# A change to a kernel

A Trainium2 kernel in raw Bass. Each change is traced through the code before it is run; then its result is given, and at the end why.

## The inputs

From the reference program:

~~~python
kernel_name = 'mk_macaron_d2_jaxref_r8_4ea749'
~~~

The reference program's inputs, by name, type and shape:

~~~text
L0_attn_x: float32 [8, 256, 128]
L0_attn_time_decay: float32 [128]
L0_attn_time_first: float32 [128]
L0_attn_W_tm: float32 [128, 384]
L0_attn_g1: float32 [128]
L0_attn_b1: float32 [128]
L0_attn_tmk: float32 [1, 1, 128]
L0_attn_tmv: float32 [1, 1, 128]
L0_attn_tmr: float32 [1, 1, 128]
L0_attn_W_cm: float32 [128, 512]
L0_attn_W_cp: float32 [512, 128]
L0_attn_g2: float32 [128]
L0_attn_b2: float32 [128]
L0_attn_cmk: float32 [1, 1, 128]
L0_attn_cmr: float32 [1, 1, 128]
L0_ffn_w_router: float32 [128, 8]
L0_ffn_fc1_w: float32 [8, 128, 256]
L0_ffn_fc2_w: float32 [8, 128, 128]
L0_ffn_gate_w: float32 [128, 256]
L0_ffn_up_w: float32 [128, 256]
L0_ffn_down_w: float32 [256, 128]
L1_attn_W_in: float32 [256, 128]
L1_attn_W_dt: float32 [16, 128]
L1_attn_b_dt: float32 [16]
L1_attn_W_B: float32 [1024, 128]
L1_attn_W_C: float32 [1024, 128]
L1_attn_W_out: float32 [128, 128]
L1_attn_A_log: float32 [16]
L1_ffn_w12: float32 [8, 256, 128]
L1_ffn_w3: float32 [8, 128, 128]
L1_ffn_shared_w1: float32 [512, 128]
L1_ffn_shared_w2: float32 [512, 128]
L1_ffn_shared_w3: float32 [128, 512]
L1_ffn_router_w: float32 [8, 128]
L1_ffn_expert_bias: float32 [8]
~~~

## The kernel

This version passes the check below. Parts that the changes do not touch are left out, as marked.

~~~python
from contextlib import ExitStack
import concourse.bass as bass
from concourse import mybir
ALU = mybir.AluOpType
ACT = mybir.ActivationFunctionType
AX = mybir.AxisListType
F32 = mybir.dt.float32
F32R = mybir.dt.float32r
BF16 = mybir.dt.bfloat16
U32 = mybir.dt.uint32
P = 128
BATCH, SEQ = 8, 256
TOKENS = BATCH * SEQ
TILES = TOKENS // P
BT = 4
BLK = BT * P
NBLK = TILES // BT
# ... lines 18 to 22 left out
        self.sem = sem
        self.base = 0
    def at(self, value):
        least = value if isinstance(value, int) else value.min_val
        assert least + self.base > 0
        return value + self.base
# ... lines 29 to 44 left out
    def load(self, sp, some=slice(None)):
# ... lines 46 to 61 left out
def three_pass(pe, out, weights, moving, start, stop):
    pe.matmul(out, weights[0], moving[0], start=start, stop=False)
    pe.matmul(out, weights[0], moving[1], start=False, stop=False)
    return pe.matmul(out, weights[1], moving[0], start=False, stop=stop)
# ... lines 66 to 69 left out
def ffn_stream(nc, tag, counts, spare, sb, ps, x, xt, consts, kinds, gate_dram, norm, loads=(), splits=(), out_dram=None, entry=None, begun=0, tail=None, heads=None, opening=None):
# ... lines 71 to 96 left out
        S, U = kind(n).shared, kind(n).units
# ... lines 98 to 119 left out
    with ExitStack() as ctx:
# ... lines 121 to 146 left out
        ps_t, ps_l = entry["banks"] if entry else [ctx.enter_context(ps(f"{tag}_ps_{n}", [P, BLK], F32)) for n in "tl"]
# ... lines 148 to 154 left out
        def by_tile(bank):
            return bank[:].rearrange("p (t h) -> p t h", h=HEADS)
# ... lines 157 to 159 left out
        def _(pe):
# ... lines 161 to 163 left out
            def up(n, u):
# ... lines 165 to 171 left out
                three_pass(pe, ps_a[:, u % 2], [t[:, unit(n, u), 0] for t in w.up], xs, True, True).then_inc(c["a"].sem, 1)
                pe.wait_ge(c["p1"].sem, c["p1"].at(g - 1))
                three_pass(pe, ps_b[:, u % 2], [t[:, unit(n, u), 1] for t in w.up], xs, True, True).then_inc(c["b"].sem, 1)
# ... lines 175 to 183 left out
            def turn_x(n):
# ... lines 185 to 190 left out
                last.then_inc(c["xt"].sem, 1)
            def route(n):
# ... lines 193 to 195 left out
                three_pass(pe, ps_l[0:EXPERTS, :], [t[:] for t in kind(n).w.router], xs, True, True).then_inc(c["lg"].sem, 1)
# ... lines 197 to 286 left out
        def _(act):
# ... lines 288 to 300 left out
            def high_x(n):
                act.wait_ge(c["xt"].sem, c["xt"].at(n + 1))
                nc.scalar.copy(xhi[:, cols(n)], ps_t[:]).then_inc(c["xhi"].sem, 1)
            def take_logits(n):
                act.wait_ge(c["lg"].sem, c["lg"].at(n + 1))
                nc.scalar.copy(logits_t[:], ps_l[0:EXPERTS, :]).then_inc(c["lgs"].sem, 1)
# ... lines 307 to 386 left out
        def _(dve):
# ... lines 388 to 416 left out
            def normal(n):
                dve.wait_ge(c["moments"].sem, c["moments"].at(n + 1))
                dve.wait_ge(c["rstd"].sem, c["rstd"].at(n + 1))
                dve.wait_ge(c["xt"].sem, c["xt"].at(n))
# ... lines 421 to 429 left out
            def choose(n):
# ... lines 431 to 433 left out
                else:
# ... lines 435 to 438 left out
                    nc.vector.tensor_tensor(key[:], score[:], kind(n).bias[:].unsqueeze(1).broadcast_to([P, BT, EXPERTS]),
# ... lines 440 to 451 left out
                nc.vector.tensor_tensor(hot[:], rank[:].unsqueeze(1).broadcast_to([P, 2, BT, EXPERTS]),
                                        topi[:, :, 0:2].rearrange("p j k -> p k j").unsqueeze(3).broadcast_to(
                                            [P, 2, BT, EXPERTS]), ALU.is_equal).then_inc(c["hot"].sem, 1)
            def add_out(n):
                dve.wait_ge(c["ot"].sem, c["ot"].at(n + 1))
                xb = x[:, bass.ts(n % NBLK, BT)]
                nc.vector.scalar_tensor_tensor(out=xb, in0=ps_o[:].rearrange("p (j c) -> p j c", j=BT), scalar=0.5,
                                               in1=xb, op0=ALU.mult, op1=ALU.add).then_inc(c["out"].sem, 1)
            def body(n):
                U = kind(n).units
                for p in range(U):
# ... lines 463 to 477 left out
                        measure(n + 3)
                    if heads and n == BLOCKS - 1:
                        if p == 5:
                            measure(BLOCKS + 2)
                        if p == 8:
# ... lines 483 to 489 stand in the diff
                            low_x(BLOCKS + 2)
                            heads.step_sizes(dve, 0, 0, BT)
                            heads.split_sums(dve, 0, 0, BT)
                    if heads and (n, p) == (BLOCKS - 2, 9):
                        heads.masks(dve)
# ... lines 495 to 502 left out
            def next_stage(n, p):
                if (n, p) in NEXT_STATS:
                    next_stats(NEXT_STATS[n, p])
                if (n, p) == (TAIL - 1, 2):
                    prepare_vectors(nc, dve, c, entry["vec"])
                if (n, p) == (TAIL, 0):
                    prepare_diagonals(nc, dve, c, entry["vec"], consts, entry)
# ... lines 510 to 638 left out
        def _(sp):
            def rows(n, between=None):
                part = n % NBLK
                sp.wait_ge(c["gts"].sem, c["gts"].at(n + 1))
                sp.dma_start(gate_dram[bass.ts(part, EXPERTS * BT)], gates_t[:]).then_inc(c["stored"].sem, 16)
                sp.wait_ge(c["stored"].sem, c["stored"].at(n * 16 + 16))
                sp.sem_inc(c["store"].sem, 1)
                for e in range(EXPERTS):
# ... lines 647 to 652 left out
                    sp.dma_start(gate_row[:, e % ROWS], source.broadcast_to([P, BLK])).then_inc(c[f"row{e % ROWS}"].sem, 16)
            def store(n):
                if out_dram is None or n < BLOCKS - NBLK:
                    return
                some = bass.ts(n % NBLK, BT)
                sp.wait_ge(c["out"].sem, c["out"].at(n + 1))
                sp.dma_start(out_dram[:, some], x[:, some]).then_inc(c["io"].sem, 16)
            if opening:
                own, source, vectors = opening
                def take(k, some):
                    sp.dma_start(x[:, some], source[:, some]).then_inc(c[f"x{k}"].sem, 16)
# ... lines 664 to 702 left out
        last = nc.vector.bn_stats(entry["stats"][:, j], x[:, j])
# ... lines 704 to 706 left out
        last = nc.vector.bn_aggr(entry["mom"][:, j], entry["stats"][:, j])
    return last
def scale_norms(nc, pool, c, consts, entry, m):
    G = nc.gpsimd
    some = slice(BT * m, BT * (m + 1))
# ... lines 712 to 720 left out
    G.tensor_tensor(r[:, 5:7], r[:, 2:4], r[:, 4:5].broadcast_to([P, 2, BT]), ALU.mult).then_inc(c["r_rs"].sem, 1)
# ... lines 722 to 725 left out
        last = nc.scalar.activation(entry[dst][m][:, j], x[:, m * BT + j], ACT.Identity, bias=r[:, bias, j:j + 1],
                                    scale=r[:, scale, j:j + 1])
# ... lines 728 to 737 left out
    V = nc.vector
    dve.wait_ge(c["rw_raw"].sem, c["rw_raw"].at(v["landed"]))
    for dst, src in (("omk", "tmk"), ("omv", "tmv"), ("omr", "tmr"), ("omck", "cmk"), ("omcr", "cmr")):
        last = V.tensor_scalar(v[dst], v[src], -1.0, 1.0, ALU.mult, ALU.add)
# ... lines 742 to 748 left out
    V = nc.vector
# ... lines 750 to 753 left out
def rwkv_phase(nc, counts, spare, sb, ps, x, xt, consts, w, v, entry, norm):
# ... lines 755 to 759 left out
    with ExitStack() as ctx:
# ... lines 761 to 770 left out
        sums, aa = (tiles(n, [P, 1 + BLK]) for n in ("sums", "aa"))
# ... lines 772 to 792 left out
        def _(pe):
# ... lines 794 to 819 left out
                pe.wait_ge(c["r_g"].sem, c["r_g"].at(m + 1))
# ... lines 821 to 843 left out
            def turn_out(m):
                h = m % 2
                pe.wait_ge(c["r_gate"].sem, c["r_gate"].at(m + 1))
                for j in range(BT):
                    b, s = j // 2, j % 2
                    part = grown[2][:, bass.ts(j, P)]
# ... lines 850 to 852 left out
            def head_turn(m):
# ... lines 854 to 857 left out
                last.then_inc(c["xt"].sem, 1)
# ... lines 859 to 927 left out
        def _(act):
            A = nc.scalar.activation
# ... lines 930 to 942 left out
            def take_z(m):
# ... lines 944 to 947 left out
                A(zf[h][:], val_bank(m)[:], ACT.Identity, bias=v["b1"], scale=v["g1"]).then_inc(c["r_zf"].sem, 1)
            def decays(m):
                h = m % 2
                act.wait_ge(c["r_low"].sem, c["r_low"].at(m + 1))
                A(t1[h][:], t1[h][:], ACT.Exp)
                A(t2[h][:], t2[h][:], ACT.Exp, scale=-1.0).then_inc(c["r_d"].sem, 1)
            def logs(m):
                h = m % 2
                act.wait_ge(c["r_S"].sem, c["r_S"].at(m + 1))
                A(sums[h][:, 1:1 + BLK], sums[h][:, 1:1 + BLK], ACT.Ln).then_inc(c["r_ln"].sem, 1)
            def factors(m):
# ... lines 959 to 961 left out
                A(t2[h][:], t2[h][:], ACT.Exp, scale=-1.0).then_inc(c["r_e"].sem, 1)
            def thresh(m):
# ... lines 964 to 967 left out
                A(th[h][:], gam[h][:], ACT.Tanh, bias=v["nuwh"], scale=0.5).then_inc(c["r_th"].sem, 1)
            def receive(m):
# ... lines 970 to 973 left out
                A(gate_of(m), mixed[4][:], ACT.Tanh, scale=0.5).then_inc(c["r_tr"].sem, 1)
            def shifted_k(m):
# ... lines 976 to 979 left out
                A(seqs(xpk[h][:]), prev(x2[h]), ACT.Copy, scale=v["omck"]).then_inc(c["r_xk"].sem, 1)
            def shifted_r(m):
# ... lines 982 to 985 left out
                A(seqs(xpr[h][:]), prev(x2[h]), ACT.Copy, scale=v["omcr"]).then_inc(c["r_xr"].sem, 1)
# ... lines 987 to 995 left out
            def take_z2(m):
# ... lines 997 to 1001 left out
                A(zf2[h][:], val_bank(m)[:], ACT.Identity, bias=v["b2"], scale=v["g2"]).then_inc(c["r_zf2"].sem, 1)
            def receive2(m):
                h = m % 2
                act.wait_ge(c["r_rr"].sem, c["r_rr"].at(m + 1))
                A(xpr[h][:], xpr[h][:], ACT.Tanh, scale=0.5).then_inc(c["r_tr2"].sem, 1)
            def head_high(m):
                act.wait_ge(c["xt"].sem, c["xt"].at(m + 1))
                nc.scalar.copy(xt[0][:, bass.ts(m, BLK)], mixed[4][:]).then_inc(c["xhi"].sem, 1)
# ... lines 1010 to 1062 left out
        def _(dve):
# ... lines 1064 to 1081 left out
                                       op0=ALU.add, op1=ALU.subtract).then_inc(c["r_g"].sem, 1)
            def parts(m):
                h = m % 2
                dve.wait_ge(c["r_g"].sem, c["r_g"].at(m + 1))
                V.tensor_scalar(t1[h][:], gam[h][:], 0.0, None, ALU.min)
                V.tensor_scalar(t2[h][:], gam[h][:], 0.0, None, ALU.max).then_inc(c["r_low"].sem, 1)
            def total(m):
                h = m % 2
                dve.wait_ge(c["r_d"].sem, c["r_d"].at(m + 1))
                V.tensor_tensor_scan(sums[h][:, 1:1 + BLK], t1[h][:], t2[h][:], 0.0, ALU.mult, ALU.add).then_inc(c["r_S"].sem, 1)
            def lead2(m):
                h = m % 2
                dve.wait_ge(c["r_ln"].sem, c["r_ln"].at(m + 1))
                V.tensor_tensor(gam[h][:], gam[h][:], sums[h][:, 0:BLK], ALU.add).then_inc(c["r_g2"].sem, 1)
# ... lines 1096 to 1200 left out
            def head_low(m):
                dve.wait_ge(c["xhi"].sem, c["xhi"].at(m + 1))
                some = bass.ts(m, BLK)
                V.tensor_tensor(xt[1][:, some], mixed[4][:], xt[0][:, some].bitcast(F32), ALU.subtract).then_inc(c["xlo"].sem, 1)
# ... lines 1205 to 1355 left out
HEADS, STATE, HEAD_DIM = 16, 64, 8
MAMBA_SEMS = ("m_pu m_first m_th m_st m_mom m_c m_rs m_tok m_t m_xh m_xl m_pj m_u m_na m_ex m_ln m_dt m_dA m_dh m_dl m_zs m_sum m_ee "
              "m_bc m_bh m_mask m_grid m_cut m_rest m_wide m_C m_H m_T m_mv m_D m_cap m_E m_CB m_off m_read m_xp m_xd m_Y m_yc m_sel m_yo m_yb m_yt m_yT m_yh m_yl m_ow "
              "m_out m_sl").split()
SPENT = (RWKV_SEMS + [None] * len(MAMBA_SEMS))[:len(MAMBA_SEMS)]
class MambaHead:
    def __init__(self, sb, nc, counts, w_dt, vec, u, xt, ident):
        self.nc, self.c, self.w_dt, self.vec, self.u, self.xt, self.ident = nc, counts, w_dt, vec, u, xt, ident
        self.exp_a = sb("mb_expa", [P, HEADS], F32)
        self.na = sb("mb_na", [P, TILES, HEADS], F32)
        self.grid = sb("mb_grid", [P, TILES, HEADS], F32)
        self.cut = sb("mb_cut", [P, 2, TILES * HEADS], F32)
        self.cut_p = [sb("mb_cut" + p, [P, 2, TILES * HEADS], F32R) for p in ("hi", "lo")]
        self.gt_f, self.le_f, self.later = (sb("mb_" + n, [P, P], F32) for n in ("gt_f", "le_f", "later"))
        self.gt, self.le = (sb("mb_" + n, [P, P], F32R) for n in ("gt", "le"))
        self.odd, self.even, self.minus_odd, self.minus_low = (sb("mb_" + n, [P, 1], F32)
                                                               for n in ("odd", "even", "minus_odd", "minus_low"))
        self.own = sb("mb_own", [P, 4], F32)
    def steps(self, pe, a, b, bank):
# ... lines 1375 to 1388 stand in the diff
        if part == 0:
            A(self.exp_a[:], self.vec["a_log"][:], ACT.Exp)
        A(some, some, ACT.Exp).then_inc(c["m_ex"].sem, 1)
        act.wait_ge(c["m_ex"].sem, c["m_ex"].at(part + 1))
        A(some, some, ACT.Ln, bias=1.0).then_inc(c["m_ln"].sem, 1)
    def step_sizes(self, dve, part, a, b):
        c, V, u, na = self.c, self.nc.vector, self.u[:, a:b], self.na[:, a:b]
        dve.wait_ge(c["m_ln"].sem, c["m_ln"].at(part + 1))
        V.scalar_tensor_tensor(out=u, in0=u, scalar=0.0, in1=na, op0=ALU.max, op1=ALU.add).then_inc(c["m_dt"].sem, 1)
        dve.wait_ge(c["m_dt"].sem, c["m_dt"].at(part + 1))
        V.scalar_tensor_tensor(out=na, in0=u, scalar=-1.0, in1=self.exp_a[:].unsqueeze(1).broadcast_to([P, b - a, HEADS]),
                               op0=ALU.mult, op1=ALU.mult).then_inc(c["m_dA"].sem, 1)
    def split_sums(self, dve, part, a, b):
        c, V = self.c, self.nc.vector
        FLOOR, GRID = -128.0, 24576.0
        flat = self.na[:, a:b].rearrange("p t h -> p (t h)")
        grid = self.grid[:, a:b].rearrange("p t h -> p (t h)")
        cut, cut_hi, cut_lo = (t[:, :, a * HEADS:b * HEADS] for t in (self.cut, *self.cut_p))
        dve.wait_ge(c["m_dA"].sem, c["m_dA"].at(part + 1))
        V.tensor_scalar(grid, flat, FLOOR, GRID, ALU.max, ALU.add).then_inc(c["m_grid"].sem, 1)
        dve.wait_ge(c["m_grid"].sem, c["m_grid"].at(4 * part + 1))
        V.tensor_scalar(cut[:, 0], grid, -GRID, None, ALU.add).then_inc(c["m_grid"].sem, 1)
        dve.wait_ge(c["m_grid"].sem, c["m_grid"].at(4 * part + 2))
        V.scalar_tensor_tensor(out=cut[:, 1], in0=flat, scalar=FLOOR, in1=cut[:, 0], op0=ALU.max,
                               op1=ALU.subtract).then_inc(c["m_grid"].sem, 1)
        dve.wait_ge(c["m_grid"].sem, c["m_grid"].at(4 * part + 3))
        V.tensor_copy(cut_hi, cut).then_inc(c["m_cut"].sem, 1)
        dve.wait_ge(c["m_cut"].sem, c["m_cut"].at(part + 1))
        V.tensor_tensor(cut_lo, cut, cut_hi.bitcast(F32), ALU.subtract).then_inc(c["m_rest"].sem, 1)
# ... lines 1418 to 1427 left out
        c, V, LATER = self.c, self.nc.vector, -32768.0
# ... lines 1429 to 1432 left out
    def row_masks(self, dve):
        c, V = self.c, self.nc.vector
# ... lines 1435 to 1440 left out
        V.tensor_reduce(self.own[:], self.ident[:].rearrange("p (g k) -> p k g", k=4), AX.X, ALU.add).then_inc(c["m_mask"].sem, 1)
class MambaTail:
    def __init__(self, sb, nc, counts, x, zs, w_out, ident):
        self.nc, self.c, self.x, self.zs, self.w_out, self.ident = nc, counts, x, zs, w_out, ident
        self.ee = sb("mb_ee", [P, 2, BATCH, HEADS], F32)
# ... lines 1446 to 1458 left out
        for part in range(3):
# ... lines 1460 to 1477 left out
    def gated(self, dve, m, seq, bank):
        c, V, yo, ytok, zs = self.c, self.nc.vector, self.yo, self.ytok, self.zs
        dve.wait_ge(c["m_sel"].sem, c["m_sel"].at(m + 1))
        V.tensor_tensor(self.by_head(yo[:]), self.turned(bank[:, 2]), self.spread(self.ee[:, 1, seq]), ALU.mult).then_inc(c["m_yo"].sem, 1)
# ... lines 1482 to 1491 left out
    def add_out(self, dve, m, seq, bank):
        c = self.c
        dve.wait_ge(c["m_ow"].sem, c["m_ow"].at(m + 1))
        xb = self.x[:, bass.ts(seq, 2)]
        self.nc.vector.tensor_tensor(xb, bank[:, 2:4], xb, ALU.add).then_inc(c["m_out"].sem, 1)
def mamba_phase(nc, counts, spare, sb, ps, x, xt, consts, w, keep, spent, norm, head, tail):
# ... lines 1498 to 1501 left out
    GROUPS = HEADS // 4
    PIECES = (0, 2, 1, 3)
    with ExitStack() as ctx:
# ... lines 1505 to 1511 left out
        dt, dA = u, head.na
        dAp = [one("dA" + p, [P, TILES, HEADS], F32R) for p in ("hi", "lo")]
        ee = tail.ee
        xp, xd = tiles("xp", [P, 2, HEADS, 32]), tiles("xd", [P, HEADS, 32])
        bc = tiles("bc", [P, 4, 4, SEQ])
# ... lines 1517 to 1520 left out
        odd, even, minus_odd, minus_low, own, later = head.odd, head.even, head.minus_odd, head.minus_low, head.own, head.later
        cut, cut_p = head.cut, head.cut_p
        wide = [one("wide" + p, [P, TILES, P], F32R) for p in ("hi", "lo")]
        off = tiles("off", [P, 4, P])
        first = [off[0][:].rearrange("p k l -> p (k l)").bitcast(F32R)] + [cut_p[1][:].rearrange("p k l -> p (k l)")] * 3
        parts = tiles("parts", [P, BLK], F32R)
        ends, starts = wide
        sm = [tiles(f"sm{q}", [P, 4, P]) for q in range(2)]
        ps_d = [ctx.enter_context(ps(f"mb_d{t}", [P, 4, P], F32)) for t in range(2)]
# ... lines 1530 to 1541 stand in the diff
            return not isinstance(m, int) or m > 0
        def head_of(q, k):
            return 4 * q + 2 * (k % 2) + k // 2
        def columns(t, r):
            return t[:, 4 * r:4 * r + 4, HEAD_DIM * r:HEAD_DIM * r + HEAD_DIM]
        def spread_rows(t, kind):
            return t[:].rearrange("p t (q r k) -> p (t q) r k", q=GROUPS, r=8)[:, :, 4 * kind:4 * kind + 4]
        def compact(t, kind):
            return t[:, kind].rearrange("p (g k) -> p g k", k=4).unsqueeze(2).broadcast_to([P, TILES * GROUPS, 4, 4])
        SOON, LATE = slice(0, BT * GROUPS), slice(BT * GROUPS, TILES * GROUPS)
        def half(q, j, more=True):
            return ps_c[((3 if more else 2) * q + j) % 2]
        @block.tensor
        def _(pe):
            def piece(h, m, k, bank):
                for j in range(4):
                    last = three_pass(pe, bank[:, j], [t[:, PIECES[k], bass.ts(j, P)] for t in w["bc"]],
                                      [q[:, bass.ts(m, SEQ)] for q in xt], True, True)
# ... lines 1560 to 1581 left out
            def products(h, m, q, t, more):
                bank_free(m, q, t, more)
                for k in (0, 2, 1, 3):
# ... lines 1585 to 1587 left out
                    last = pe.matmul(half(q, t, more)[:, k, 0:SEQ - t * P], bc[h][state, r, j, bass.ts(t, P)],
                                     bc[h][state, 2 + r, j, t * P:SEQ], start=True, stop=True)
                last.then_inc(c["m_CB"].sem, 1)
            def cumulate(g, bank):
# ... lines 1592 to 1594 left out
                last.then_inc(c["m_C"].sem, 1)
            def outputs(h, m, q):
# ... lines 1597 to 1601 left out
                for part in range(3):
                    for k in range(4):
# ... lines 1604 to 1607 left out
                        last = pe.matmul(ps_yt[quarter, part], lhs, rhs, start=q == 0 and part == 0,
                                         stop=q == GROUPS - 1 and part == 2)
                last.then_inc(c["m_Y"].sem, 1)
            def turn_head(b, bank):
# ... lines 1612 to 1614 left out
                last.then_inc(c["xt"].sem, 1)
            def section(h, m, first=False, more=True, head=None, group=None):
                for q in range(GROUPS):
                    decay(h, m, q)
                    products(h, m, q, 0, more)
                    if q == 3 and not more:
                        tail.turn_y(pe, m - 1, ps_y)
                    if q == 1 and not first:
                        pe.wait_ge(c["m_T"].sem, c["m_T"].at(min(m + 2, 4) if isinstance(m, int) else 4))
                        if head is not None:
                            pe.wait_ge(c["xlo"].sem, c["xlo"].at(head + 1))
                        tail.to_tokens(pe, m - 1, ps_y)
# ... lines 1627 to 1631 left out
                    if q == 0 and head is not None:
                        pe.wait_ge(c["m_out"].sem, c["m_out"].at(m - 1))
                        turn_head(head, ps_y)
                    if first and q == 1:
                        pe.wait_ge(c["m_ee"].sem, c["m_ee"].at(2))
                        sums(1, 2, BATCH)
                    if group and q == (3 if first else 0):
                        if first:
                            pe.wait_ge(c["m_ee"].sem, c["m_ee"].at(3))
                            pe.wait_ge(c["m_wide"].sem, c["m_wide"].at(2))
                        else:
                            pe.wait_ge(c["m_T"].sem, c["m_T"].at(group))
                            pe.wait_ge(c["m_out"].sem, c["m_out"].at(m - 1))
                        cumulate(group, sums_of[group])
                    if q == 3 and not first and more:
                        tail.turn_y(pe, m - 1, ps_y)
# ... lines 1648 to 1650 left out
                if not first:
                    tail.project_out(pe, m - 1, ps_y)
            def turn():
                pe.wait_ge(c["m_tok"].sem, c["m_tok"].at(1))
                for t in range(BT):
                    last = pe.transpose(ps_y[:, t], xn[:, t], ident[:])
                last.then_inc(c["m_t"].sem, 1)
            def sums(part, a, b):
                pe.wait_ge(c["m_dl"].sem, c["m_dl"].at(part + 1))
# ... lines 1660 to 1677 stand in the diff
            for name, k in credit.items():
                pe.sem_inc(c[name].sem, k)
            project(0)
            project(1)
            pe.wait_ge(c["m_first"].sem, c["m_first"].at(1))
            cumulate(0, sums_of[0])
# ... lines 1684 to 1694 stand in the diff
            section(0, 0, first=True, group=1)
            section(1, 1, group=2)
            section(0, 2, group=3)
            with pe.Fori(0, 2) as i:
                section(1, i * 2 + 3)
                section(0, i * 2 + 4, head=i)
# ... lines 1701 to 1703 left out
        def _(act):
            A = nc.scalar.activation
            def take_bc(h, m, k, bank):
                act.wait_ge(c["m_bc"].sem, c["m_bc"].at(m * 4 + (k + 1)))
                nc.scalar.copy(bc[h][:, PIECES[k]], bank[:]).then_inc(c["m_bh"].sem, 1)
            def take_yt(h, m):
                act.wait_ge(c["m_Y"].sem, c["m_Y"].at(m * 4 + 4))
                nc.scalar.copy(yt[:], ps_yt[:, 0:3]).then_inc(c["m_yc"].sem, 1)
            def bend(m):
                act.wait_ge(c["m_sl"].sem, c["m_sl"].at(m))
                A(bent, zs[:, bass.ds(m * 2, 2)], ACT.Tanh).then_inc(c["m_th"].sem, 1)
            def high_head(b, bank):
                act.wait_ge(c["xt"].sem, c["xt"].at(b + 1))
                nc.scalar.copy(xt[0][:, bass.ts(b, BLK)], bank[:].rearrange("p j c -> p (j c)")).then_inc(c["xhi"].sem, 1)
            def section(h, m, first=False, more=True, head=None, group=None):
                for q in range(GROUPS):
                    for t in range(2):
                        g = m * 8 + (2 * q + t)
                        act.wait_ge(c["m_cap"].sem, c["m_cap"].at(g + 1))
                        A(sm[q % 2][t][:], sm[q % 2][t][:], ACT.Exp).then_inc(c["m_E"].sem, 1)
                        if t == 0:
                            act.wait_ge(c["m_CB"].sem, c["m_CB"].at(g + 1))
                            nc.scalar.copy(off[q % 2][:], half(q, 0, more)[:, :, P:SEQ]).then_inc(c["m_off"].sem, 1)
                            if q == 3 and not more:
                                tail.take_y(act, m - 1, ps_y)
# ... lines 1729 to 1736 left out
                    if q == 0 and head is not None:
                        high_head(head, ps_y)
                    if q == 1 and not first:
                        bend(m - 1)
                    if q == 3 and not first and more:
                        tail.take_y(act, m - 1, ps_y)
                    if more:
                        take_bc(1 - h, m + 1, q, half(q, 2))
            def take_x():
                act.wait_ge(c["m_t"].sem, c["m_t"].at(1))
                nc.scalar.copy(xt[0][:, bass.ts(3, BLK)], ps_y[:].rearrange("p j c -> p (j c)")).then_inc(c["m_xh"].sem, 1)
            def take_in(k):
                act.wait_ge(c["m_pj"].sem, c["m_pj"].at(k + 1))
                tiles2 = slice(2 * k, 2 * k + 2)
                nc.scalar.copy(xraw[:, tiles2], ps_in[k % 2][:, :, 0:P])
                A(zs[:, tiles2], ps_in[k % 2][:, :, P:2 * P], ACT.Copy, scale=0.5).then_inc(c["m_zs"].sem, 1)
            def take_sums(g):
                act.wait_ge(c["m_C"].sem, c["m_C"].at(g + 1))
                if g == 1:
                    act.wait_ge(c["m_wide"].sem, c["m_wide"].at(2))
                elif g:
                    act.wait_ge(c["m_T"].sem, c["m_T"].at(g))
# ... lines 1759 to 1765 stand in the diff
                if kind:
                    last.then_inc(c["m_wide"].sem, 1)
            take_in(0)
            take_in(1)
            take_sums(0)
            take_x()
# ... lines 1772 to 1785 stand in the diff
            section(0, 2, group=3)
            with act.Fori(0, 2) as i:
                section(1, i * 2 + 3)
                section(0, i * 2 + 4, head=i)
            section(1, BATCH - 1, more=False)
# ... lines 1791 to 1793 left out
        def _(dve):
            V = nc.vector
            def widen_first():
# ... lines 1797 to 1800 left out
                last.then_inc(c["m_first"].sem, 1)
            def split_decays(part, a, b):
                V.tensor_copy(dAp[0][:, a:b], dA[:, a:b]).then_inc(c["m_dh"].sem, 1)
                dve.wait_ge(c["m_dh"].sem, c["m_dh"].at(part + 1))
                V.tensor_tensor(dAp[1][:, a:b], dA[:, a:b], dAp[0][:, a:b].bitcast(F32), ALU.subtract).then_inc(c["m_dl"].sem, 1)
            def widen_late():
                for kind in range(2):
                    last = V.tensor_copy(spread_rows(wide[1], kind)[:, LATE], compact(cut_p[1], kind)[:, LATE])
                last.then_inc(c["m_wide"].sem, 1)
            def row_parts(g, bank):
                dve.wait_ge(c["m_H"].sem, c["m_H"].at(g + 1))
                V.scalar_tensor_tensor(out=parts[g % 2][:], in0=first[g].bitcast(F32), scalar=minus_low[:],
                                       in1=bank[:].rearrange("p t l -> p (t l)"), op0=ALU.mult,
                                       op1=ALU.add).then_inc(c["m_T"].sem, 1)
                dve.wait_ge(c["m_T"].sem, c["m_T"].at(g + 1))
                some = slice(g * BT, g * BT + BT)
                of = parts[g % 2][:].bitcast(F32).rearrange("p (t l) -> p t l", t=BT)
                V.tensor_scalar(ends[:, some], of, even[:], odd[:], ALU.mult, ALU.add)
                V.tensor_scalar(starts[:, some], of, minus_odd[:], even[:], ALU.mult, ALU.add).then_inc(c["m_grid"].sem, 1)
# ... lines 1820 to 1826 left out
            def capped(m, q, t, first):
# ... lines 1828 to 1831 left out
                V.scalar_tensor_tensor(out=sm[q % 2][t][:], in0=ps_d[t][:], scalar=0.0,
                                       in1=later[:].unsqueeze(1).broadcast_to([P, 4, P]), op0=ALU.min,
                                       op1=ALU.add).then_inc(c["m_cap"].sem, 1)
            def silu(m):
                dve.wait_ge(c["m_th"].sem, c["m_th"].at(m + 1))
                some = zs[:, bass.ds(m * 2, 2)]
# ... lines 1838 to 1855 left out
            def low_head(b, bank):
                dve.wait_ge(c["xhi"].sem, c["xhi"].at(b + 1))
                some = bass.ts(b, BLK)
                V.tensor_tensor(xt[1][:, some], bank[:].rearrange("p j c -> p (j c)"), xt[0][:, some].bitcast(F32),
                                ALU.subtract).then_inc(c["xlo"].sem, 1)
            def section(h, m, first=False, more=True, measured=None, head=None, group=None):
                for q in range(GROUPS):
# ... lines 1863 to 1868 left out
                    for t in range(2):
                        decayed(m, q, t, more)
                        if (q, t) == (3, 0) and not more:
                            tail.low_y(dve, m - 1, ps_y)
# ... lines 1873 to 1878 left out
                    if q == 0 and head is not None:
                        low_head(head, ps_y)
                    if q == 2 and not first:
                        silu(m - 1)
                        dve.wait_ge(c["m_sl"].sem, c["m_sl"].at(m))
                        tail.gated(dve, m - 1, m - 1, ps_y)
                    if q == 3 and not first and more:
                        tail.low_y(dve, m - 1, ps_y)
                    if q == 3 and measured is not None:
                        normal_head(measured)
                if not first:
                    tail.add_out(dve, m - 1, m - 1, ps_y)
# ... lines 1891 to 1903 left out
            def low_x():
                dve.wait_ge(c["m_xh"].sem, c["m_xh"].at(1))
                some = bass.ts(3, BLK)
                V.tensor_tensor(xt[1][:, some], ps_y[:].rearrange("p j c -> p (j c)"), xt[0][:, some].bitcast(F32),
                                ALU.subtract).then_inc(c["m_xl"].sem, 1)
            measured_last()
            widen_first()
            normed()
# ... lines 1912 to 1918 stand in the diff
            section(0, 0, first=True, group=1)
            section(1, 1, group=2)
            section(0, 2, group=3)
            with dve.Fori(0, 2) as i:
                section(1, i * 2 + 3, measured=i)
                section(0, i * 2 + 4, head=i)
# ... lines 1925 to 1927 left out
        def _(pool):
            G = nc.gpsimd
            def inputs(h, m, used):
                if used:
                    pool.wait_ge(c["m_Y"].sem, c["m_Y"].at(m * 4 - 4))
                for t in range(2):
                    xin = xraw[:, m * 2 + t].rearrange("p (h d) -> p h d", d=HEAD_DIM)
                    for r in range(GROUPS):
                        s = slice(4 * r, 4 * r + 4)
                        last = G.tensor_tensor(columns(xp[h][:, t], r), xin[:, s],
                                               dt[:, m * 2 + t, s].unsqueeze(2).broadcast_to([P, 4, HEAD_DIM]), ALU.mult)
                last.then_inc(c["m_xp"].sem, 1)
                pool.wait_ge(c["m_xp"].sem, c["m_xp"].at(m + 1))
                for r in range(GROUPS):
                    last = G.tensor_tensor(columns(xd[h], r), columns(xp[h][:, 0], r),
                                           ee[:, 0, m, 4 * r:4 * r + 4].unsqueeze(2).broadcast_to([P, 4, HEAD_DIM]), ALU.mult)
                last.then_inc(c["m_xd"].sem, 1)
            def ranges(h, m):
                if m_positive(m) and not (isinstance(m, int) and m < 2):
                    pool.wait_ge(c["m_D"].sem, c["m_D"].at(m * 8 - 8))
                col = own[:].rearrange("p (b a) -> p a b", a=2).unsqueeze(3).broadcast_to([P, 2, 2, P])
                for t in range(2):
                    G.tensor_tensor(mv[t][h][:].rearrange("p (a b) l -> p a b l", a=2),
                                    ends[:, m * 2 + t].bitcast(F32).unsqueeze(1).unsqueeze(1).broadcast_to([P, 2, 2, P]),
                                    col, ALU.mult)
                G.tensor_copy(rows[h][:], starts[:, bass.ds(m * 2, 2)]).then_inc(c["m_mv"].sem, 1)
# ... lines 1954 to 1957 left out
            def section(h, m, first=False, more=True, measured=None):
                for q in range(GROUPS):
# ... lines 1960 to 1965 left out
                    if q == 2 and first:
                        pool.wait_ge(c["m_ee"].sem, c["m_ee"].at(2))
# ... lines 1968 to 1979 left out
            pool.wait_ge(c["m_grid"].sem, c["m_grid"].at(4))
            ranges(0, 0)
            pool.wait_ge(c["m_ee"].sem, c["m_ee"].at(1))
            inputs(0, 0, False)
            section(0, 0, first=True)
            pool.wait_ge(c["m_grid"].sem, c["m_grid"].at(8))
            pool.wait_ge(c["m_ee"].sem, c["m_ee"].at(3))
            section(1, 1)
            section(0, 2)
            pool.wait_ge(c["m_grid"].sem, c["m_grid"].at(10))
            with pool.Fori(0, 2) as i:
# ... lines 1991 to 1999 stand in the diff
                    "m_xp": 1, "m_xd": 1, "m_Y": 4, "m_yc": 1, "m_sel": 1, "m_yo": 1, "m_yb": 1, "m_yt": 1, "m_yT": 1,
                    "m_yh": 1, "m_yl": 1, "m_ow": 1, "m_out": 1, "m_th": 1, "m_sl": 1}.items():
        c[name].base += k * BATCH
def program(nc, a, out):
    with ExitStack() as ctx:
        def sb(name, shape, dt):
            return ctx.enter_context(nc.sbuf_tensor(name, shape, dt))
        def sem(name):
            return ctx.enter_context(nc.semaphore(name))
        x = sb("x", [P, TILES, P], F32)
        xt = [sb(f"xt_{s}", [P, TOKENS], F32R) for s in ("hi", "lo")]
        consts = {
            "ident": sb("ident", [P, P], F32),
            "iota8": sb("iota8", [P, BT, EXPERTS], F32),
            "minus_half": sb("minus_half", [P, TILES], F32),
# ... lines 2015 to 2019 left out
        names = ("a b sil p1 hhi hlo prod row0 row1 row2 row3 store stored down route xn xt xhi xlo lg lgs lgt gth gates gt gts acc_s ot out "
# ... lines 2021 to 2044 left out
        def owned(scope):
            return lambda name, shape, dt: scope.enter_context(nc.sbuf_tensor(name, shape, dt))
# ... lines 2047 to 2052 left out
        kept = {"xraw": sb("mb_xraw", [P, TILES, P], F32)}
        mb_vec = {"b_dt": sb("mb_bdt", [P, HEADS], F32), "a_log": sb("mb_alog", [P, HEADS], F32)}
        stage_a = kept["xraw"][:].rearrange("p t c -> p (t c)")
        stage_b = sb("mb_stage", [P, 3 * P + HEADS], F32)
        mb_raws = [stage_b[:, 0:2 * P], stage_b[:, 3 * P:3 * P + HEADS], stage_b[:, 2 * P:3 * P],
                   stage_a[:, 0:8 * P], stage_a[:, 8 * P:16 * P]]
        row = [P, HEADS]
        mb_sources = [a["L1_attn_W_in"], a["L1_attn_W_dt"], a["L1_attn_W_out"], a["L1_attn_W_B"], a["L1_attn_W_C"]]
        mb = RawWeights(None, counts, "mb", [(None, [(whole, source)], None, None) for source in mb_sources], [
            (mb_vec["b_dt"][:], a["L1_attn_b_dt"].rearrange("(q e) -> q e", q=1).broadcast_to(row)),
            (mb_vec["a_log"][:], a["L1_attn_A_log"].rearrange("(q e) -> q e", q=1).broadcast_to(row))], raws=mb_raws)
        layer0 = ctx.enter_context(ExitStack())
        w0 = FfnWeights(owned(layer0), "w0", 2)
        w0_jobs = ffn_jobs(
            w0, a["L0_ffn_gate_w"].rearrange("d (s i) -> d s i", i=P), a["L0_ffn_up_w"].rearrange("d (s i) -> d s i", i=P),
# ... lines 2068 to 2075 stand in the diff
        rwkv_scope = layer0.enter_context(ExitStack())
        rw = {n: owned(rwkv_scope)(f"rw_{n}", [P, k, P], F32) for n, k in (("tm", 3), ("cm", 4), ("cp", 4), ("tmrow", 3))}
        names = {"w": "time_decay", "u": "time_first", "g1": "g1", "b1": "b1", "g2": "g2", "b2": "b2", "tmk": "tmk",
                 "tmv": "tmv", "tmr": "tmr", "cmk": "cmk", "cmr": "cmr"}
        vec = owned(rwkv_scope)("rw_vec", [P, len(names) + 6], F32)
        v = {n: vec[:, k:k + 1] for k, n in enumerate(list(names) + ["omk", "omv", "omr", "omck", "omcr", "nuwh"])}
# ... lines 2082 to 2086 left out
        entry = {n: owned(rwkv_scope)("rw_" + n, shape, F32) for n, shape in (
            ("stats", [P, TILES, 6]), ("mom", [P, TILES, 2]), ("rs", [P, NBLK, 7, BT]), ("diag", [P, 3, P]), ("half_ident", [P, P]))}
        for n in ("ytok", "ztok"):
            entry[n] = [owned(rwkv_scope)(f"rw_{n}{h}", [P, BT, P], F32) for h in range(NBLK)]
        entry.update(vec=v, weights=rw, y0=owned(rwkv_scope)("rw_y00", [P, BT * P // SEQ, SEQ + 1], F32),
# ... lines 2092 to 2094 left out
        for q, n in enumerate(("tmk", "tmv", "tmr")):
            vectors.append((rw["tmrow"][:, q], a["L0_attn_" + n].rearrange("q r p -> q (r p)").broadcast_to([P, P])))
        vectors.append((bias[:], a["L1_ffn_expert_bias"].rearrange("(a e) -> a e", a=1).broadcast_to([P, EXPERTS])))
# ... lines 2098 to 2104 left out
        S = w0.shared
# ... lines 2106 to 2109 left out
        def mamba_head():
            kept["u"] = stage_b[:, 0:TILES * HEADS].rearrange("p (t h) -> p t h", h=HEADS)
            return MambaHead(owned(ctx), nc, counts, mb_w["dt"], mb_vec, kept["u"], xt, consts["ident"])
        def mamba_stage(head):
            keep = owned(ctx)
            kept.update(zs=keep("mb_zs", [P, TILES, P], F32))
            tail = MambaTail(keep, nc, counts, x, kept["zs"], mb_w["out"], consts["ident"])
            mamba_phase(nc, counts, spare, scoped, ps, x, xt, consts, mb_w, kept, w0.down, norm, head, tail)
# ... lines 2118 to 2123 left out
        for k, stage in enumerate(STAGES):
# ... lines 2125 to 2128 left out
            if stage[:3] == "ffn" and (k == 0 or STAGES[k - 1][:3] != "ffn"):
# ... lines 2130 to 2133 left out
                head = mamba_head() if later == "mamba" else None
# ... lines 2135 to 2175 left out
~~~

## The check

Each version is built for the chip and then run in the instruction-level simulator with its race detector on. The run must end, and the outputs must be finite and agree with the reference within bounds. A version can fail by a data race, a semaphore race, a deadlock, NaN or inf, wrong values, a read of memory that it has not written, or a refusal by the build. The simulator fills memory that was never written with NaN and refuses most reads of bytes that still belong to an earlier tile. The race detector takes semaphore waits and drains, with what follows from them, as order. Queue order serves between TensorE's matmuls and transposes, except in the row-tile case below; on another engine it does not order a compute instruction's write after an earlier compute instruction's read, whatever the distance. It also counts as data races, when nothing orders them, two engines on one PSUM bank and 32-partition quadrant, reads included; two matmuls from different row tiles of one tiling mode into one bank and quadrant; and two Pool instructions in which different Q7 cores both read or both write the same 16 partitions, the cores being counted from each operand's start partition. A wait on an engine's compute instruction covers its earlier compute instructions. Most reads of SBUF or PSUM bytes last written under another tensor's name are refused, padding included.

## Change 1, to the kernel above

~~~diff
--- before.py
+++ after.py
@@ -483,7 +483,10 @@
                             normal(BLOCKS + 2)
                         if p == 3:
                             dve.wait_ge(c["raw_lo"].sem, c["raw_lo"].at(len(splits)))
-                            heads.biased(dve, 0, 0, BT, by_tile(ps_l))
+                            dve.wait_ge(c["m_pu"].sem, c["m_pu"].at(1))
+                            heads.biased(0, BT, by_tile(ps_l)[:, 0:BT]).then_inc(c["m_u"].sem, 1)
+                            dve.wait_ge(c["m_u"].sem, c["m_u"].at(1))
+                            heads.minus_size(0, BT).then_inc(c["m_na"].sem, 1)
                         if p == 7:
                             heads.row_masks(dve)
                         if p == 10:
@@ -1375,14 +1378,13 @@
         for t in range(a, b):
             last = three_pass(pe, bank[:, t], [q[:, bass.ts(t, P)] for q in self.xt], self.w_dt, True, True)
         last.then_inc(self.c["m_pu"].sem, 1)
-    def biased(self, dve, part, a, b, bank):
-        c, V, some = self.c, self.nc.vector, self.u[:, a:b]
-        dve.wait_ge(c["m_pu"].sem, c["m_pu"].at(part + 1))
-        V.tensor_tensor(some, bank[:, a:b], self.vec["b_dt"][:].unsqueeze(1).broadcast_to([P, b - a, HEADS]),
-                        ALU.add).then_inc(c["m_u"].sem, 1)
-        dve.wait_ge(c["m_u"].sem, c["m_u"].at(part + 1))
-        V.scalar_tensor_tensor(out=self.na[:, a:b], in0=some, scalar=-1.0, in1=some, op0=ALU.mult,
-                               op1=ALU.min).then_inc(c["m_na"].sem, 1)
+    def biased(self, a, b, steps):
+        return self.nc.vector.tensor_tensor(self.u[:, a:b], steps, self.vec["b_dt"][:].unsqueeze(1).broadcast_to(
+            [P, b - a, HEADS]), ALU.add)
+    def minus_size(self, a, b):
+        some = self.u[:, a:b]
+        return self.nc.vector.scalar_tensor_tensor(out=self.na[:, a:b], in0=some, scalar=-1.0, in1=some, op0=ALU.mult,
+                                                   op1=ALU.min)
     def softplus(self, act, part, a, b):
         c, A, some = self.c, self.nc.scalar.activation, self.na[:, a:b]
         act.wait_ge(c["m_na"].sem, c["m_na"].at(part + 1))
@@ -1530,12 +1532,11 @@
         ps_c = [ctx.enter_context(ps(f"mb_c{t}", [P, 4, SEQ], F32)) for t in range(2)]
         ps_yt = ctx.enter_context(ps("mb_pyt", [P, 4, P], F32))
         ps_y = ctx.enter_context(ps("mb_y", [P, 4, P], F32))
-        ps_u = ps_yt[:, 0:2].rearrange("p t (m h) -> p (t m) h", h=HEADS)
         sums_of = (ps_d[0], ps_y, ps_y, ps_y)
         ps_in = [ps_c[k].rearrange("p (t f) s -> p t (f s)", t=2) for k in range(2)]
         xn = sm[0][0]
         bent = cut[:, 0].rearrange("p (t c) -> p t c", t=2)
-        ps_sum = ps_y[:, 0:2].rearrange("p t (m h) -> p t m h", h=HEADS)
+        ps_sum = [t[:, 0:2].rearrange("p t (m h) -> p t m h", h=HEADS) for t in (ps_yt, ps_y)]
         block = ctx.enter_context(nc.Block())
         ident = consts["ident"]
         def m_positive(m):
@@ -1660,18 +1661,22 @@
                 for t, tri in ((0, head.gt), (1, head.le)):
                     for k in range(2):
                         some = dAp[k][:].rearrange("p (m t) h -> p t m h", t=2)[:, t, a:b]
-                        last = pe.matmul(ps_sum[:, t, a:b], tri[:], some, start=k == 0, stop=k == 1)
+                        last = pe.matmul(ps_sum[part][:, t, a:b], tri[:], some, start=k == 0, stop=k == 1)
                 last.then_inc(c["m_sum"].sem, 1)
             def project(k):
                 if k >= 2:
                     pe.wait_ge(c["m_zs"].sem, c["m_zs"].at(k - 1))
+                if k >= 4:
+                    pe.wait_ge(c["m_u"].sem, c["m_u"].at(k - 2))
+                name, columns = ("in_dt", 2 * P + HEADS) if k >= 2 else ("in", 2 * P)
                 for t in range(2):
-                    last = three_pass(pe, ps_in[k % 2][:, t, 0:2 * P], [q[:, bass.ts(2 * k + t, P)] for q in xt],
-                                      w["in"], True, True)
+                    last = three_pass(pe, ps_in[k % 2][:, t, 0:columns], [q[:, bass.ts(2 * k + t, P)] for q in xt],
+                                      w[name], True, True)
                 last.then_inc(c["m_pj"].sem, 1)
             def begin_piece(k):
                 if k < 2:
                     pe.wait_ge(c["m_zs"].sem, c["m_zs"].at(7 + k))
+                    pe.wait_ge(c["m_u"].sem, c["m_u"].at(6 + k))
                 else:
                     pe.wait_ge(c["m_bh"].sem, c["m_bh"].at(k - 1))
                 piece(0, 0, k, ps_c[k % 2])
@@ -1684,11 +1689,12 @@
             turn()
             project(2)
             project(3)
+            sums(0, 0, 2)
+            project(4)
+            project(5)
             pe.wait_ge(c["m_xl"].sem, c["m_xl"].at(1))
-            head.steps(pe, BT, TILES, ps_u)
-            sums(0, 0, 2)
-            for k in range(4, 8):
-                project(k)
+            project(6)
+            project(7)
             for k in range(4):
                 begin_piece(k)
             pe.wait_ge(c["m_T"].sem, c["m_T"].at(1))
@@ -1759,7 +1765,7 @@
                 nc.scalar.copy(first[g], sums_of[g][:].rearrange("p t l -> p (t l)")).then_inc(c["m_H"].sem, 1)
             def take_ends(part, a, b):
                 act.wait_ge(c["m_sum"].sem, c["m_sum"].at(part + 1))
-                A(ee[:, :, a:b], ps_sum[:, :, a:b], ACT.Exp).then_inc(c["m_ee"].sem, 1)
+                A(ee[:, :, a:b], ps_sum[part][:, :, a:b], ACT.Exp).then_inc(c["m_ee"].sem, 1)
             def widen_high(kind):
                 act.wait_ge(c["m_cut"].sem, c["m_cut"].at(2))
                 last = nc.scalar.copy(spread_rows(wide[0], kind)[:, LATE], compact(cut_p[0], kind)[:, LATE])
@@ -1772,14 +1778,14 @@
             take_in(2)
             take_in(3)
             take_ends(0, 0, 1)
-            take_in(4)
-            take_in(5)
+            for k in range(4, 8):
+                take_in(k)
+            take_bc(0, 0, 0, ps_c[0])
             head.softplus(act, 1, BT, TILES)
-            take_in(6)
-            take_in(7)
+            take_bc(0, 0, 1, ps_c[1])
             take_ends(0, 1, 2)
-            for k in range(4):
-                take_bc(0, 0, k, ps_c[k % 2])
+            take_bc(0, 0, 2, ps_c[0])
+            take_bc(0, 0, 3, ps_c[1])
             section(0, 0, first=True, group=1)
             act.wait_ge(c["m_rest"].sem, c["m_rest"].at(2))
             section(1, 1, group=2)
@@ -1912,7 +1918,11 @@
             split_decays(0, 0, BT)
             row_parts(0, sums_of[0])
             low_x()
-            head.biased(dve, 1, BT, TILES, ps_u)
+            for k in range(2, 8):
+                dve.wait_ge(c["m_pj"].sem, c["m_pj"].at(k + 1))
+                head.biased(2 * k, 2 * k + 2, ps_in[k % 2][:, :, 2 * P:2 * P + HEADS]).then_inc(c["m_u"].sem, 1)
+            dve.wait_ge(c["m_u"].sem, c["m_u"].at(7))
+            head.minus_size(BT, TILES).then_inc(c["m_na"].sem, 1)
             head.step_sizes(dve, 1, BT, TILES)
             head.split_sums(dve, 1, BT, TILES)
             split_decays(1, BT, TILES)
@@ -1991,9 +2001,9 @@
                 section(1, i * 2 + 3, measured=i)
                 section(0, i * 2 + 4)
             section(1, BATCH - 1, more=False)
-    for name, k in {"m_mask": 1, "m_grid": 10, "m_cut": 2, "m_rest": 2, "m_wide": 2, "m_pu": 2, "m_first": 1, "m_C": 4, "m_H": 4, "m_T": 4,
+    for name, k in {"m_mask": 1, "m_grid": 10, "m_cut": 2, "m_rest": 2, "m_wide": 2, "m_pu": 1, "m_first": 1, "m_C": 4, "m_H": 4, "m_T": 4,
                     "m_st": 1, "m_mom": 1, "m_c": 1, "m_rs": 1, "m_tok": 1, "m_t": 1, "m_xh": 1, "m_xl": 1, "m_pj": 8, "m_zs": 8,
-                    "m_u": 2, "m_na": 2, "m_ex": 2, "m_ln": 2, "m_dt": 2, "m_dA": 2, "m_dh": 2, "m_dl": 2, "m_sum": 2, "m_ee": 3,
+                    "m_u": 7, "m_na": 2, "m_ex": 2, "m_ln": 2, "m_dt": 2, "m_dA": 2, "m_dh": 2, "m_dl": 2, "m_sum": 2, "m_ee": 3,
                     "filled": 3}.items():
         c[name].base += k
     for name, k in {"m_bc": 4, "m_bh": 4, "m_mv": 1, "m_D": 8, "m_E": 8, "m_cap": 8, "m_CB": 8, "m_off": 4, "m_read": 8,
@@ -2068,8 +2078,9 @@
             a["L0_ffn_down_w"].rearrange("(s i) c -> i s c", i=P), a["L0_ffn_fc1_w"].rearrange("e d r -> d e r"),
             a["L0_ffn_fc2_w"].rearrange("e i c -> i e c"), a["L0_ffn_w_router"])
         flat = [t[:].rearrange("p s a c -> p (s a c)") for t in w0.up]
-        mb_w = {n: [t[:, a:b] for t in flat] for n, a, b in (("bc", 0, 16 * P), ("in", 16 * P, 18 * P), ("out", 18 * P, 19 * P),
-                                                             ("dt", 19 * P, 19 * P + HEADS))}
+        mb_w = {n: [t[:, a:b] for t in flat] for n, a, b in (("bc", 0, 16 * P), ("in", 16 * P, 18 * P), ("dt", 18 * P, 18 * P + HEADS),
+                                                             ("in_dt", 16 * P, 18 * P + HEADS),
+                                                             ("out", 18 * P + HEADS, 19 * P + HEADS))}
         places = [mb_w["in"], mb_w["dt"], mb_w["out"]] + [[t[:, 8 * k * P:8 * (k + 1) * P] for t in mb_w["bc"]] for k in range(2)]
         mb.jobs = [(None, parts, *place) for (_, parts, _, _), place in zip(mb.jobs, places)]
         mb_w["bc"] = [t.rearrange("p (r c) -> p r c", r=4) for t in mb_w["bc"]]
~~~

### Trace

1. The hunks, in order.
- Line 483: `biased` and `minus_size` inlined for part 0; waits on `m_pu` 1 and `m_u` 1; reads `ps_l`.
- Line 1375: `biased` and `minus_size` lose their own waits and increments; they write `u` and `na`.
- Line 1530: `ps_u` removed; `ps_sum` becomes a pair, part 0 in `ps_yt`, part 1 in `ps_y`.
- Line 1660: `sums` writes `ps_sum[part]`. `project(k)` writes 272 columns per tile for k ≥ 2 and waits on `m_u` for k ≥ 4. `begin_piece` waits on `m_u` 6 + k.
- Line 1684: PE order; `head.steps(pe, BT, TILES, ps_u)` removed; the `m_xl` wait moves to before `project(6)`.
- Line 1759: `take_ends` reads `ps_sum[part]`.
- Line 1772: ACT order of `take_in`, `take_bc`, `softplus`, `take_ends`.
- Line 1912: DVE reads `ps_in[k % 2][:, :, 256:272]` for k = 2..7, each after `m_pj` k + 1.
- Line 1991: bases, `m_pu` 1 and `m_u` 7.
- Line 2068: weight layout; `dt` follows `in`, `in_dt` spans both, `out` shifts by 16.

2. Part 0 in the stream. The waits that left `biased` come back inline: `m_pu` at 1 before the read of `ps_l`, `m_u` at 1 before `minus_size`. `by_tile(ps_l)[:, 0:BT]` is the former `bank[:, a:b]` with a = 0, b = 4. The instruction sequence is the one from before.

3. Counts. `m_pu`: only the stream's `steps` remains, so 1, matching the new base. `m_u`: 1 from part 0 plus 6 for k = 2..7 gives 7, matching. After `biased` for k the value is k, provided the base is not raised between the stream and `mamba_phase`; those lines are left out. `m_na` stays at 2. DVE's `m_u.at(7)` before `minus_size(BT, TILES)` covers tiles 4..15 of `u`, written two at a time for k = 2..7.

4. Weights. `in` is 2048..2304, `dt` 2304..2320, `out` 2320..2448. The old end was 19·128 + 16 = 2448, so nothing grows. `in_dt` is 2048..2320, all of it covered by the places `in` and `dt`, which are views of the same `w0.up` tensors. The moving operand has 272 columns, below 512. The splits that fill the places are left out.

5. Geometry of `ps_in`. `ps_c[k]` is [128, 4, 256] fp32, 4096 bytes per partition, two banks. `ps_in[k]` is [128, 2, 512], so t = 0 is the first bank and t = 1 the second. The output `[:, t, 0:272]` is 1088 bytes inside one bank. DVE may read PSUM, and it has one PSUM input here, so the operand is legal. Columns 256..272 are written by `project(k)` under the name `mb_c{k % 2}` before `m_pj` reaches k + 1.

6. Can PE overwrite a bank that DVE or ACT still reads?
- `project(4)` writes `ps_c[0]`: it waits `m_zs` 3 (`take_in(2)` done) and `m_u` 2 (`biased` for k = 2 done).
- `project(5)` waits `m_zs` 4 and `m_u` 3; `project(7)` waits `m_zs` 6 and `m_u` 5, the readers of `ps_c[1]` for k = 5.
- `project(2)` and `project(3)` follow k = 0 and 1, which have no DVE reader; `m_zs` 1 and 2 suffice.
- `begin_piece(0)` waits `m_zs` 7 and `m_u` 6; `begin_piece(1)` waits 8 and 7.
Every write after read on `ps_c` has its wait.

7. Are the two readers of `ps_in` ordered with each other? For k = 2:
- ACT: `act.wait_ge(c["m_pj"].sem, c["m_pj"].at(k + 1))`, then `nc.scalar.copy(xraw[:, tiles2], ps_in[k % 2][:, :, 0:P])` and the copy of `P:2 * P`. These read both banks of `ps_c[0]` on all 128 partitions.
- DVE: `dve.wait_ge(c["m_pj"].sem, c["m_pj"].at(k + 1))`, then `biased` on columns 256..272 of the same two banks, all four quadrants.
DVE's earlier waits in the printed prologue are `m_dh` (its own), `m_H` 1 (`take_sums(0)`), `m_T` (its own) and `m_xh` 1 (`take_x`). ACT runs `take_in(0)`, `take_in(1)`, `take_sums(0)`, `take_x()`, and only then `take_in(2)`. So DVE knows of ACT up to `take_x`, one step short. `m_pj` 3 carries only `m_zs` 1 and ACT work that precedes `turn`. `measured_last`, `widen_first` and `normed` are left out, but they stand before `row_parts(0)`, and the printed loop has no wait on `m_zs`.
In the other direction, ACT waits only on `m_pj` 3, and PE first waits on `m_u` at `project(4)`. Neither read is ordered before the other.

8. The later trips. k = 4: `m_pj` 5 carries `m_zs` 3 and `m_u` 2, which concern k = 2, not `take_in(4)` or `biased` for 4. k = 7: `m_pj` 8 carries `m_zs` 6 and `m_u` 5. All six trips have the pair unordered. The Trainium skill, "PSUM — Partial Sum Buffer", states that a ScalarE read with a VectorE read on one bank and quadrant raises the collision error, disjoint columns included. The check counts this pairing as a data race.

9. The moved `m_xl` wait. `project(k)` reads `xt` tiles 2k and 2k + 1. Block 3 of `xt`, written by `take_x` and `low_x`, is tiles 12..15, first read by `project(6)`, directly after the wait. `project(4)` and `project(5)` read tiles 8..11, outside that block.

10. `sums(0, 0, 2)` now runs ahead of the `m_xl` wait, when `ps_y` may still be read by `low_x`. It writes `ps_yt` instead, which closes that concern. It waits `m_dl` 1. The `start=True` for t = 1 clears the bank's bits after the t = 0 group has ended. `take_ends(0, 0, 1)` and `take_ends(0, 1, 2)` both read `ps_yt` on ACT after `m_sum` 1. `sums(1, 2, BATCH)` follows `m_ee.at(2)` and writes `ps_y`; the `m_xl` wait precedes it on PE. The waits of `outputs`, the next writer of `ps_yt`, are left out.

11. A cycle? `project(4)` needs `biased` for k = 2, which needs `low_x`, `take_x`, `turn` and `project(2)`, all earlier on PE. ACT: `take_bc(0, 0, 0)` needs `begin_piece(0)`, hence `take_in(6)` and `m_u` 6, both free of later ACT work. `softplus` needs `m_na` 2, hence `m_pj` 8. `begin_piece(2)` needs `m_bh` 1 from the first `take_bc`. The chain resolves in order.

12. Weighing. Counts, weights, writes after reads and the wait graph hold on the printed lines. The ACT and DVE reads of the `ps_c` banks are unordered on every schedule, first at k = 2 between `take_in(2)` and `biased(4, 6, ...)`. No printed line points to a build refusal or an earlier fault. The run is expected to stop on this PSUM bank conflict, reported as a data race.

Verdict before the run: it fails with a data race (chance of passing: 5 in 100).

### Result

The version failed with a data race.

~~~text
PsumBankConflict: PSUM bank conflict (core 0): Activation READ(mb_c0) and the earlier DVE READ(mb_c0) both use PSUM bank 2, partitions 0-31, and nothing orders them: the earlier instruction is DVE instruction #838 and engine Activation is only synchronized with DVE instructions through #831.
Prior Instruction I-7904 : DVE TensorTensor wait:S[r_g]>=7 out=[dt.float32@mb_stage_set+64:[[400, 128], [1, 32]]] in=[dt.float32@mb_c0_set+256:[[1024, 128], [512, 2], [1, 16]], dt.float32@mb_bdt_set:[[16, 128], [0, 2], [1, 16]]] op=AluOpType.add  update:S[r_low]++1
Current Instruction I-7495 : ACT TensorCopy wait:S[r_g]>=7 out=[dt.float32@mb_xraw_set+512:[[2048, 128], [1, 256]]] in=[dt.float32@mb_c0_set:[[1024, 128], [512, 2], [1, 128]]] 
~~~

## Trying a fix

Step 7 found this fault: DVE #838 is `biased(4, 6, ...)` and the Activation TensorCopy is `take_in(2)`, both behind `m_pj` 3 (`r_g` 7) on `mb_c0`. For all six k, DVE must wait on `m_zs` k + 1, whose increment ends `take_in(k)` and already follows `m_pj` k + 1.

~~~diff
--- before.py
+++ after.py
@@ -1920,5 +1920,5 @@
             low_x()
             for k in range(2, 8):
-                dve.wait_ge(c["m_pj"].sem, c["m_pj"].at(k + 1))
+                dve.wait_ge(c["m_zs"].sem, c["m_zs"].at(k + 1))
                 head.biased(2 * k, 2 * k + 2, ps_in[k % 2][:, :, 2 * P:2 * P + HEADS]).then_inc(c["m_u"].sem, 1)
             dve.wait_ge(c["m_u"].sem, c["m_u"].at(7))
~~~

Each `biased` then follows both ACT reads of its banks, and the matmuls through them. PE's `m_u` waits hold back the next writers, so later ACT reads are ordered too. No count changes, and `take_in(2)` to `take_in(7)` need no later DVE step, so no cycle arises. The remaining risk is the left-out waits of `outputs` on `ps_yt`; these likely wait for ACT work after `take_ends(0, 1, 2)`. A pass is likely. Chance of passing: 88 in 100.

The patched version passed the check.

The pass confirms that the unordered reads were the fault; the patched version was not run on a chip. The patch cures it for all six k and keeps the change, but gives up any overlap of `biased` with the `take_in` of the same k. The reverse order, `take_in(k)` waiting on `m_u` at k for k ≥ 2, was another place, which was not run; the try's "must" was therefore too strong. The forecast's word on `outputs` was a guess at left-out lines.

## Why change 1 failed

The rule is in the check: two engines on one bank and quadrant, reads included, are a data race when nothing orders them; by the Trainium skill, "PSUM — Partial Sum Buffer", two engines there at the same time collide, reads included. Before the change, `take_in` was the only printed reader of `ps_in`; DVE read the steps of tiles 4 to 15 from `ps_u` in `ps_yt`.

On a chip, overlapping reads raise `PSUM_COLLISION` and mostly return wrong data, according to that page; how often these two would overlap is not run.

The trace in hindsight. Step 7 decided it and holds: both readers wait only on `m_pj`, and DVE knows ACT only up to `take_x`. The run bears out the k = 2 pair that step 12 puts first. Step 11 places `low_x` and `take_x` on PE, which is wrong: they run on DVE and ACT. Its conclusion stands, because the PE work that they need comes before `project(4)`.

Step 3 rested on left-out lines for the base of `m_u`, step 4 on the weight splits, step 7 on `measured_last`, `widen_first` and `normed`, and step 10 on the waits of `outputs`. The failure shows that the left-out prologue did not order the pair. The patched version keeps the other lines and passes, which settles those doubts for the simulator only. Step 8's later trips were not run separately; the repair covers all six.

To carry over. When a change adds a second engine as reader of a PSUM bank and 32-partition quadrant, check that waits, direct or through another engine, order one read before the other, in either direction. A shared wait on the matmul orders both readers after the producer but not with each other, and disjoint columns do not help.
